# Start-up of the bottom MLP: dense input transposed straight to 16 partitions, first layer fed from it by loop-dependent slices, bias loads split in two groups

A Trainium2 kernel in raw Bass, reviewed for correctness before it was run.

## The reference

~~~python
import numpy as np
import jax
import jax.numpy as jnp
def _softmax(x, axis=-1):
    return jax.nn.softmax(x, axis=axis)
def _gelu(x):
    return jax.nn.gelu(x, approximate=True)
def _silu(x):
    return jax.nn.silu(x)
def _sigmoid(x):
    return jax.nn.sigmoid(x)
def _layernorm(x, axis=-1, eps=1e-05):
    m = jnp.mean(x, axis=axis, keepdims=True)
    v = jnp.var(x, axis=axis, keepdims=True)
    return (x - m) / jnp.sqrt(v + eps)
def _scatter_add(tgt, idx, src, axis=0):
    return tgt.at[idx].add(src)
def _segment_sum(src, seg, n):
    return jax.ops.segment_sum(src, seg, n)
kernel_name = 'mk_rec_standalone_d1_rec_r8_8bbeec'
def setup_inputs(seed: int=0):
    np.random.seed(seed)
    _w = jnp.asarray
    def _rec_inputs():
        import jax
        import jax.numpy as jnp
        _rk = jax.random.key(seed)
        r_numerical = 8.7408e-05 + 1.0001 * jax.random.normal(jax.random.fold_in(_rk, 1), (2048, 13), jnp.float32)
        r_cat_features = jnp.stack([jax.random.randint(jax.random.fold_in(jax.random.fold_in(_rk, 2), 0), (2048,), 2, 12500, jnp.int32), jax.random.randint(jax.random.fold_in(jax.random.fold_in(_rk, 2), 1), (2048,), 1, 99999, jnp.int32), jax.random.randint(jax.random.fold_in(jax.random.fold_in(_rk, 2), 2), (2048,), 0, 12500, jnp.int32), jax.random.randint(jax.random.fold_in(jax.random.fold_in(_rk, 2), 3), (2048,), 0, 12500, jnp.int32), jax.random.randint(jax.random.fold_in(jax.random.fold_in(_rk, 2), 4), (2048,), 10, 99997, jnp.int32), jax.random.randint(jax.random.fold_in(jax.random.fold_in(_rk, 2), 5), (2048,), 0, 99993, jnp.int32), jax.random.randint(jax.random.fold_in(jax.random.fold_in(_rk, 2), 6), (2048,), 2, 99999, jnp.int32), jax.random.randint(jax.random.fold_in(jax.random.fold_in(_rk, 2), 7), (2048,), 1, 99995, jnp.int32), jax.random.randint(jax.random.fold_in(jax.random.fold_in(_rk, 2), 8), (2048,), 0, 12500, jnp.int32), jax.random.randint(jax.random.fold_in(jax.random.fold_in(_rk, 2), 9), (2048,), 2, 99999, jnp.int32), jax.random.randint(jax.random.fold_in(jax.random.fold_in(_rk, 2), 10), (2048,), 0, 99999, jnp.int32), jax.random.randint(jax.random.fold_in(jax.random.fold_in(_rk, 2), 11), (2048,), 6, 99999, jnp.int32), jax.random.randint(jax.random.fold_in(jax.random.fold_in(_rk, 2), 12), (2048,), 0, 99999, jnp.int32), jax.random.randint(jax.random.fold_in(jax.random.fold_in(_rk, 2), 13), (2048,), 3, 99996, jnp.int32), jax.random.randint(jax.random.fold_in(jax.random.fold_in(_rk, 2), 14), (2048,), 0, 99999, jnp.int32), jax.random.randint(jax.random.fold_in(jax.random.fold_in(_rk, 2), 15), (2048,), 3, 99997, jnp.int32), jax.random.randint(jax.random.fold_in(jax.random.fold_in(_rk, 2), 16), (2048,), 0, 99999, jnp.int32), jax.random.randint(jax.random.fold_in(jax.random.fold_in(_rk, 2), 17), (2048,), 0, 99998, jnp.int32), jax.random.randint(jax.random.fold_in(jax.random.fold_in(_rk, 2), 18), (2048,), 10, 99997, jnp.int32), jax.random.randint(jax.random.fold_in(jax.random.fold_in(_rk, 2), 19), (2048,), 0, 99999, jnp.int32), jax.random.randint(jax.random.fold_in(jax.random.fold_in(_rk, 2), 20), (2048,), 0, 12500, jnp.int32), jax.random.randint(jax.random.fold_in(jax.random.fold_in(_rk, 2), 21), (2048,), 1, 12500, jnp.int32), jax.random.randint(jax.random.fold_in(jax.random.fold_in(_rk, 2), 22), (2048,), 1, 99997, jnp.int32), jax.random.randint(jax.random.fold_in(jax.random.fold_in(_rk, 2), 23), (2048,), 2, 12500, jnp.int32), jax.random.randint(jax.random.fold_in(jax.random.fold_in(_rk, 2), 24), (2048,), 1, 12500, jnp.int32), jax.random.randint(jax.random.fold_in(jax.random.fold_in(_rk, 2), 25), (2048,), 2, 99995, jnp.int32)], axis=1)
        return (r_numerical, r_cat_features)
    r_numerical, r_cat_features = _rec_inputs()
    def _L0_rec_setup():
        import jax, jax.numpy as jnp
        import numpy as np
        B = 4096
        NUM_DENSE = 13
        PAD_DENSE = 16
        T = 26
        V = 12500
        E = 128
        BOTTOM_DIMS = [512, 256, 128]
        TOP_DIMS = [1024, 1024, 512, 256, 1]
        N_FEAT = T + 1
        PAIR = N_FEAT * (N_FEAT - 1) // 2
        TOP_IN = PAIR + E
        TOP_PAD = 480
        def _glorot(key, fan_in, fan_out):
            s = np.sqrt(2.0 / (fan_in + fan_out))
            return jax.random.normal(key, (fan_in, fan_out), jnp.float32) * s
        key = jax.random.key(seed)
        ks = jax.random.split(key, 32)
        inp = {'numerical': jax.random.normal(ks[0], (B, NUM_DENSE), jnp.float32), 'cat_features': jax.random.randint(ks[1], (B, T), 0, V, jnp.int32), 'emb_tables': jax.random.normal(ks[2], (T, V, E), jnp.float32) * 0.01}
        d_in = PAD_DENSE
        for i, d in enumerate(BOTTOM_DIMS):
            inp[f'bw{i}'] = _glorot(ks[3 + 2 * i], d_in, d)
            inp[f'bb{i}'] = jax.random.normal(ks[4 + 2 * i], (d,), jnp.float32) * np.sqrt(1.0 / d)
            d_in = d
        d_in = TOP_PAD
        for i, d in enumerate(TOP_DIMS):
            inp[f'tw{i}'] = _glorot(ks[12 + 2 * i], d_in, d)
            inp[f'tb{i}'] = jax.random.normal(ks[13 + 2 * i], (d,), jnp.float32) * np.sqrt(1.0 / d)
            d_in = d
        return inp
    _L0_rec_all = _L0_rec_setup()
    _L0_rec_in = {k: v for k, v in _L0_rec_all.items() if k in ('emb_tables', 'bw0', 'bb0', 'bw1', 'bb1', 'bw2', 'bb2', 'tw0', 'tb0', 'tw1', 'tb1', 'tw2', 'tb2', 'tw3', 'tb3', 'tw4', 'tb4')}
    del _L0_rec_all
    return {'r_numerical': r_numerical, 'r_cat_features': r_cat_features, 'L0_rec_emb_tables': _L0_rec_in['emb_tables'], 'L0_rec_bw0': _L0_rec_in['bw0'], 'L0_rec_bb0': _L0_rec_in['bb0'], 'L0_rec_bw1': _L0_rec_in['bw1'], 'L0_rec_bb1': _L0_rec_in['bb1'], 'L0_rec_bw2': _L0_rec_in['bw2'], 'L0_rec_bb2': _L0_rec_in['bb2'], 'L0_rec_tw0': _L0_rec_in['tw0'], 'L0_rec_tb0': _L0_rec_in['tb0'], 'L0_rec_tw1': _L0_rec_in['tw1'], 'L0_rec_tb1': _L0_rec_in['tb1'], 'L0_rec_tw2': _L0_rec_in['tw2'], 'L0_rec_tb2': _L0_rec_in['tb2'], 'L0_rec_tw3': _L0_rec_in['tw3'], 'L0_rec_tb3': _L0_rec_in['tb3'], 'L0_rec_tw4': _L0_rec_in['tw4'], 'L0_rec_tb4': _L0_rec_in['tb4']}
def reference(r_numerical, r_cat_features, L0_rec_emb_tables, L0_rec_bw0, L0_rec_bb0, L0_rec_bw1, L0_rec_bb1, L0_rec_bw2, L0_rec_bb2, L0_rec_tw0, L0_rec_tb0, L0_rec_tw1, L0_rec_tb1, L0_rec_tw2, L0_rec_tb2, L0_rec_tw3, L0_rec_tb3, L0_rec_tw4, L0_rec_tb4):
    import jax
    import jax.numpy as jnp
    def _L0_rec_ref(numerical, cat_features, emb_tables, bw0, bb0, bw1, bb1, bw2, bb2, tw0, tb0, tw1, tb1, tw2, tb2, tw3, tb3, tw4, tb4):
        import jax, jax.numpy as jnp
        import numpy as np
        B = 4096
        NUM_DENSE = 13
        PAD_DENSE = 16
        T = 26
        V = 12500
        E = 128
        BOTTOM_DIMS = [512, 256, 128]
        TOP_DIMS = [1024, 1024, 512, 256, 1]
        N_FEAT = T + 1
        PAIR = N_FEAT * (N_FEAT - 1) // 2
        TOP_IN = PAIR + E
        TOP_PAD = 480
        def _glorot(key, fan_in, fan_out):
            s = np.sqrt(2.0 / (fan_in + fan_out))
            return jax.random.normal(key, (fan_in, fan_out), jnp.float32) * s
        b = numerical.shape[0]
        x = jnp.pad(numerical, ((0, 0), (0, PAD_DENSE - NUM_DENSE)))
        for w, bias in ((bw0, bb0), (bw1, bb1), (bw2, bb2)):
            x = jax.nn.relu(x @ w + bias)
        bottom_out = x
        emb_out = jax.vmap(lambda tab, idx: tab[idx], in_axes=(0, 1), out_axes=1)(emb_tables, cat_features)
        feats = jnp.concatenate([bottom_out[:, None, :], emb_out], axis=1)
        Z = jnp.einsum('bnd,bmd->bnm', feats, feats)
        iu, ju = jnp.triu_indices(N_FEAT, k=1)
        pair = Z[:, iu, ju]
        x = jnp.concatenate([bottom_out, pair, jnp.zeros((b, TOP_PAD - TOP_IN), feats.dtype)], axis=1)
        tops = ((tw0, tb0), (tw1, tb1), (tw2, tb2), (tw3, tb3), (tw4, tb4))
        for i, (w, bias) in enumerate(tops):
            x = x @ w + bias
            if i < len(tops) - 1:
                x = jax.nn.relu(x)
        return x
    y = _L0_rec_ref(r_numerical, r_cat_features, L0_rec_emb_tables, L0_rec_bw0, L0_rec_bb0, L0_rec_bw1, L0_rec_bb1, L0_rec_bw2, L0_rec_bb2, L0_rec_tw0, L0_rec_tb0, L0_rec_tw1, L0_rec_tb1, L0_rec_tw2, L0_rec_tb2, L0_rec_tw3, L0_rec_tb3, L0_rec_tw4, L0_rec_tb4)
    return y
_drawn_inputs = setup_inputs
def setup_inputs(seed=0):
    import zlib
    import numpy as np
    out = dict(_drawn_inputs(seed))
    spreads = {}
    factors = {}
    for name, (base, spread) in spreads.items():
        noise = np.random.default_rng([zlib.crc32(name.encode()), seed]).standard_normal(out[name].shape)
        drawn = base * np.exp(spread * noise) if base else spread * noise
        out[name] = jnp.asarray(drawn.astype(out[name].dtype))
    for name, factor in factors.items():
        out[name] = (out[name] * factor).astype(out[name].dtype)
    return out
~~~

## The kernel before

This version passed the check below.

~~~python
from contextlib import ExitStack
import concourse.bass as bass
from concourse import mybir
P = 128
F32 = mybir.dt.float32
F32R = mybir.dt.float32r
I32 = mybir.dt.int32
U32 = mybir.dt.uint32
ALU = mybir.AluOpType
ACT = mybir.ActivationFunctionType
CH = 256
BATCH = 64
CUTS = (0, 4, 7, 10, 13)
PAIR_D, PAIR_M = 13, 9
XEND = 1
XSTEP = 2
LASTPACE = 0.8
PACE = 0.9
AHEAD = 8
def dlrm(nc, x, cat, emb, bw, bb, tw, tb, pair_rows, out):
    S, ND = x.shape
    T, V, E = emb.shape
    F = T + 1
    NCH, NB = S // CH, S // BATCH
    G = CH // 4
    GPB = BATCH * T // P
    STEPS = CH // 16
    NI = S * T // P
    IR = NI // 4
    D0, D1, D2 = (w.shape[1] for w in bw)
    KB = bw[0].shape[0]
    H0, H1, H2, H3, _ = (w.shape[1] for w in tw)
    KX = tw[0].shape[0]
    D, MT = PAIR_D, PAIR_M
    XK = [P, MT * D, MT * D, MT * D + 1]
    assert E == P and D2 == P and KX == sum(XK) and F == 2 * D + 1 == 3 * MT
    assert GPB == CUTS[-1] and GPB * P == BATCH * T
    assert (26 * IR) % 26 == 0 and (P * IR) % T == 0
    with ExitStack() as ctx:
        def sb(name, shape, dt=F32):
            return ctx.enter_context(nc.sbuf_tensor(name, shape, dt))
        def psum(name, shape):
            return ctx.enter_context(nc.psum_tensor(name, shape, F32))
        def sem(name):
            return ctx.enter_context(nc.semaphore(name))
        unit = 512
        NU = (4 * H0 + 8 * H1 + 8 * H2 + 4 * H3) // unit
        w_hi = sb("w_hi", [P, NU * unit], F32R)
        w_lo = sb("w_lo", [P, NU * unit], F32R)
        w_last = sb("w_last", [P, 2])
        base = [0, 4 * H0, 4 * H0 + 8 * H1, 4 * H0 + 8 * H1 + 8 * H2]
        b_bot = sb("b_bot", [P, (D0 + D1 + D2) // P])
        b_top = sb("b_top", [P, (H0 + H1 + H2 + H3) // P])
        b_last = sb("b_last", [1, 1])
        ident = sb("ident", [P, P])
        idx = sb("idx", [P, NI], I32)
        pair_idx = sb("pair_idx", [P, 3], I32)
        idx_now = sb("idx_now", [P, 2, GPB], I32)
        offs = sb("offs", [P, GPB])
        offs_t = sb("offs_t", [P, GPB])
        bottom = sb("bottom", [P, S])
        rows = sb("rows", [P, GPB, E])
        feat = sb("feat", [P, BATCH, 32])
        gram = sb("gram", [P, F, G])
        act_f = sb("act_f", [P, 2, CH])
        stage = sb("stage", [P, 2, unit])
        ybuf = sb("ybuf", [1, CH])
        with nc.sbuf_tensor("early", [P, 7936], F32) as early:
            xT = early[:, 0:S]
            wb0 = early[:, S:S + P]
            x_now = early[:, S + P:S + P + CH]
            wb1 = early[:, S + 512:S + 1536].rearrange("p (k n) -> p k n", k=4)
            wb2 = early[:, S + 1536:S + 1792].rearrange("p (k n) -> p k n", k=2)
            x1 = early[:, S + 1792:S + 2816].rearrange("p (t n) -> p t n", t=4)
            x2 = early[:, S + 2816:S + 3328].rearrange("p (t n) -> p t n", t=2)
            early_slot = [early[:, S + 3328 + k * unit:S + 3328 + (k + 1) * unit] for k in range(5)]
            slots = [early_slot[4], act_f[:].rearrange("p a n -> p (a n)"), stage[:, 0, :], stage[:, 1, :]] + \
                early_slot[0:4]
            pair_slots = [stage[:].rearrange("p a n -> p (a n)"), early[:, S + 3328:S + 3328 + 2 * unit],
                          early[:, S + 3328 + 2 * unit:S + 3328 + 4 * unit]]
        arena = sb("arena", [P, 6144], F32R)
        xin = sb("xin", [P, 2, 4, CH], F32R)
        h0 = arena[:, 0:4096].rearrange("p (a t n) -> p a t n", a=2, t=8)
        h1 = arena[:, 4096:6144].rearrange("p (a t n) -> p a t n", a=2, t=4)
        h2 = h0[:, :, 4:8]
        h3 = stage[:, 0, :].rearrange("p (t n) -> p t n", t=2)
        rows_flat = rows[:].rearrange("p i e -> p (i e)")
        cat_i = rows_flat[0:IR, 0:512].bitcast(I32)
        cat_f = rows_flat[0:IR, 512:1024]
        cat_w = rows_flat[0:IR, 1024:1536]
        gram_flat = gram[:].rearrange("p f g -> p (f g)")
        x_raw = gram_flat[:, 0:16 * ND].rearrange("p (b d) -> p b d", d=ND)
        x_pad = bottom[:].rearrange("p (b r d) -> p b r d", r=4, d=32)
        FW = F + D
        Z = nc.dram_tensor("gram_scratch", (4, 32 * FW * G), F32, kind="Internal").ap()
        Z_out = Z.rearrange("j (m f g) -> (j m) f g", m=32, f=FW)
        Z_in = Z[:, 0:F * (FW + 1) * G].rearrange("j (m d g) -> m d j g", m=F, d=FW + 1)
        ps_t = psum("ps_t", [P, 2, 512])
        ps_g = psum("ps_g", [P, 2, 512])
        ps_m = psum("ps_m", [P, 2, 512])
        ps_a = psum("ps_a", [P, 2, 512])
        const_done = sem("const_done")
        zero_done = sem("zero_done")
        cat_in = sem("cat_in")
        x_loaded = sem("x_loaded")
        wb_in = sem("wb_in")
        bias_in = sem("bias_in")
        cat_step = sem("cat_step")
        offs_step = sem("offs_step")
        idx_turned = sem("idx_turned")
        idx_ready = sem("idx_ready")
        idx_copied = sem("idx_copied")
        steps_begun = sem("steps_begun")
        x_padded = sem("x_padded")
        x_now_ready = sem("x_now_ready")
        x_turned = sem("x_turned")
        xT_step = sem("xT_step")
        stage_in = [sem(f"stage_in{i}") for i in range(len(slots))]
        w_split = sem("w_split")
        w_high = sem("w_high")
        gathered = [sem(f"gathered{i}") for i in range(4)]
        rows_turned = sem("rows_turned")
        feat_ready = sem("feat_ready")
        gram_done = sem("gram_done")
        gram_out = sem("gram_out")
        z_written = sem("z_written")
        z_wrapped = sem("z_wrapped")
        pair_idx_in = sem("pair_idx_in")
        pair_weights = [sem(f"pair_weights{i}") for i in range(3)]
        pairs_in = [sem(f"pairs_in{i}") for i in range(3)]
        x_high = sem("x_high")
        x_ready = sem("x_ready")
        bot_mm = sem("bot_mm")
        bot_ev = sem("bot_ev")
        mlp_mm = sem("mlp_mm")
        mlp_ev = sem("mlp_ev")
        h_high = sem("h_high")
        h_split = sem("h_split")
        l2_step = sem("l2_step")
        y_out = sem("y_out")
        PRE = 3
        OUTS = ([("L0", m) for m in range(PRE, 8)] + [("L1", m) for m in range(8)] +
                [("L2", m) for m in range(4)] + [("N0", m) for m in range(PRE)] +
                [("L3", m) for m in range(2)] + [("L4", 0)])
        NO = len(OUTS)
        SPLIT = [o for o in OUTS if o[0] in ("L0", "L1", "L2", "N0")]
        NS = len(SPLIT)
        MM = [o for o in OUTS if o[0] in ("L0", "L1", "N0", "L3")]
        NM = len(MM)
        assert NS % 2 == 0 and NM % 2 == 0
        def out_no(c, o):
            return PRE + c * NO + OUTS.index(o) + 1
        def split_no(c, o):
            return PRE + c * NS + SPLIT.index(o) + 1
        def half(o, of):
            return (PRE + of.index(o)) % 2
        def body_order(pace):
            items = [(("L0", m), 1.28) for m in range(PRE, 8)]
            for m in range(8):
                items.append((("L1", m), 2.56))
                if m == 1:
                    items.append((("X", 0), 0.0))
                if m:
                    items.append((("A", m - 1), 1.28))
            items.append((("A", 7), 1.28))
            for k in range(3):
                items.insert(len(items) - XEND - k * XSTEP, (("X", 3 - k), 0.0))
            items += [(("N0", m), 1.28) for m in range(PRE)]
            items += [(("L3", m), 1.28) for m in range(2)] + [(("L4", 0), 0.85)]
            whole = sum(t for _, t in items)
            order, at, n = [], 0.0, 0
            for o, t in items:
                while n < STEPS and (at >= (n + 0.5) * pace * whole / STEPS and n < STEPS - 1 or o[0] == "L4"):
                    order.append(("prep", n))
                    n += 1
                order.append(o)
                at += t
            return order
        ORDER, LAST_ORDER = body_order(PACE), body_order(LASTPACE)
        LEFT = STEPS - AHEAD
        def body_items(last, preps):
            for o in LAST_ORDER if preps == LEFT else ORDER:
                if last and o[0] in ("N0", "X"):
                    continue
                if o[0] == "prep" and o[1] > preps:
                    continue
                yield o
        def lead_parts(i, k, first):
            if first:
                return [(1, (range(0, 4), range(4, 5), range(5, 6), range(6, 7))[k])]
            return [(i * 2 + k // 2, (range(0, 5), range(5, 7))[k % 2])]
        def bottom_bank(i):
            return (ps_m, ps_a)[i // 2 % 2][:, i % 2, 0:CH]
        block = ctx.enter_context(nc.Block())
        def jg(ap):
            return ap.rearrange("p (g j) -> p j g", j=4)
        @block.sync
        def _(sp):
            sp.dma_start(cat_i, cat.rearrange("s t -> (s t)").rearrange("(b a q) -> a b q", a=IR, q=P))\
                .then_inc(cat_in, 16)
            sp.dma_start(pair_idx[:], pair_rows).then_inc(pair_idx_in, 16)
            sp.dma_start(x_raw, x.rearrange("(p b) d -> p b d", b=16)).then_inc(x_loaded, 16)
            for i in range(4):
                sp.dma_start(wb0[32 * i:32 * i + KB], bw[0][:, i * P:(i + 1) * P]).then_inc(wb_in, 16)
            sp.dma_start(wb1, bw[1].rearrange("(k p) n -> p k n", p=P)).then_inc(wb_in, 16)
            sp.dma_start(wb2, bw[2].rearrange("(k p) n -> p k n", p=P)).then_inc(wb_in, 16)
            ctx.enter_context(nc.allow_non_contiguous_dma(reason="biases and last weights, once"))
            col = 0
            for b in bb:
                n = b.shape[0] // P
                sp.dma_start(b_bot[:, col:col + n], b.rearrange("(k p) -> p k", p=P)).then_inc(bias_in, 16)
                col += n
            col = 0
            for b in tb[:4]:
                n = b.shape[0] // P
                sp.dma_start(b_top[:, col:col + n], b.rearrange("(k p) -> p k", p=P)).then_inc(bias_in, 16)
                col += n
            sp.dma_start(b_last[:], tb[4].rearrange("(a b) -> a b", a=1)).then_inc(bias_in, 16)
            sp.dma_start(w_last[:], tw[4].rearrange("(k p) n -> p (k n)", p=P)).then_inc(bias_in, 16)
            for u in range(2):
                sp.dma_start(slots[u], tw[0][0:P, u * unit:(u + 1) * unit]).then_inc(stage_in[u], 16)
            u = len(slots)
            for w in tw[1:4]:
                K, N = w.shape
                per = min(N, unit)
                step = unit // per
                for k in range(0, K // P, step):
                    for n in range(0, N, per):
                        sp.wait_ge(w_split, u - len(slots) + 1)
                        src = w[k * P:(k + step) * P, n:n + per].rearrange("(k p) n -> p k n", k=step)
                        dst = slots[u % len(slots)].rearrange("p (k n) -> p k n", k=step)
                        sp.dma_start(dst, src).then_inc(stage_in[u % len(slots)], 16)
                        u += 1
            assert u == NU
            def relayout(c, first=False):
                sp.wait_ge(gram_out, (c + 1) * STEPS)
                if not first:
                    for k in range(3):
                        sp.wait_ge(pairs_in[k], c * 64)
                sp.dma_start(Z_out[:, 0:F], gram[:]).then_inc(z_written, 16)
                sp.dma_start(Z_out[:, F:FW], gram[:, 0:D]).then_inc(z_wrapped, 16)
                if first:
                    sp.wait_ge(w_split, NU)
                else:
                    sp.wait_ge(mlp_mm, out_no(c - 1, ("L0", 7)))
                sp.wait_ge(z_written, (c + 1) * 16)
                sp.wait_ge(z_wrapped, (c + 1) * 16)
                for k in range(3):
                    for j in range(4):
                        sp.dma_start(xin[0:MT * D, 1, 1 + k, j * G:(j + 1) * G].bitcast(F32),
                                     Z_in[k * MT:(k + 1) * MT, 1:D + 1, j]).then_inc(pairs_in[k], 16)
            relayout(0, True)
            with sp.Fori(0, NCH - 1) as c:
                relayout(c + 1)
            sp.wait_ge(y_out, NCH * 16 + 16)
        @block.gpsimd
        def _(pool):
            nc.gpsimd.memset(bottom[:].rearrange("p (a d) -> p a d", d=32)[:, :, ND:], 0.0)\
                .then_inc(zero_done, 1)
            nc.gpsimd.iota(idx_now[:, 0, :], [[-2, GPB]], base=T, channel_multiplier=1).then_inc(const_done, 1)
            nc.gpsimd.memset(ident[:], 0.0).then_inc(zero_done, 1)
            pool.wait_ge(zero_done, 2)
            nc.gpsimd.affine_select(out=ident[:], in_=ident[:], compare_op=ALU.not_equal, fill=1.0, base=0,
                                    pattern=[[-1, P]], channel_multiplier=1).then_inc(const_done, 1)
            pool.wait_ge(const_done, 2)
            nc.gpsimd.memset(xin[96:128, 1, 3, :].bitcast(F32), 0.0).then_inc(zero_done, 1)
            pool.wait_ge(zero_done, 3)
            nc.gpsimd.memset(feat[:, :, F:], 0.0).then_inc(zero_done, 1)
            table = emb.rearrange("t v e -> (t v) e")
            pool.wait_ge(pair_idx_in, 16)
            for k in range(3):
                nc.gpsimd.indirect_dma_start(pair_slots[k], None, tw[0],
                                             bass.IndirectOffsetOnAxis(ap=pair_idx[:, k:k + 1].bitcast(U32), axis=0))\
                    .then_inc(pair_weights[k], 16)
            pool.wait_ge(idx_ready, 1)
            def batch(b, side, first=False):
                nc.gpsimd.tensor_copy(idx_now[:, side, :], idx[:, bass.ds(b * GPB, GPB)]).then_inc(idx_copied, 1)
                pool.wait_ge(idx_copied, b + 1)
                for k in range(4):
                    if not first:
                        pool.wait_ge(rows_turned, (b - 1) * 4 + k + 1)
                    pool.sem_inc(steps_begun, 1)
                    for i in range(CUTS[k], CUTS[k + 1]):
                        nc.gpsimd.indirect_dma_start(
                            rows[:, i, :], None, table,
                            bass.IndirectOffsetOnAxis(ap=idx_now[:, side, i:i + 1].bitcast(U32), axis=0),
                        ).then_inc(gathered[k], 16)
            batch(0, 0, True)
            batch(1, 1)
            with pool.Fori(1, NB // 2) as i:
                batch(i * 2, 0)
                batch(i * 2 + 1, 1)
        @block.scalar
        def _(act):
            def gram_quad(n, col, side):
                act.wait_ge(gram_done, n + 1)
                last = nc.scalar.copy(gram[:, :, bass.ds(col, 4)],
                                      ps_g[:, side, 0:4 * F].rearrange("p (g f) -> p f g", g=4))
                last.then_inc(gram_out, 1)
            xTv = xT.rearrange("d (p b) -> d b p", b=16)
            act.wait_ge(zero_done, 1)
            act.wait_ge(x_loaded, 16)
            nc.scalar.copy(x_pad[:, :, :, 0:ND], x_raw.unsqueeze(2).to_broadcast([P, 16, 4, ND]))\
                .then_inc(x_padded, 1)
            for k in range(4):
                act.wait_ge(x_turned, k + 1)
                nc.scalar.copy(xTv[:, 4 * k:4 * k + 4, :],
                               (ps_t, ps_g)[k // 2][:, k % 2, :].rearrange("d (b p) -> d b p", b=4))\
                    .then_inc(xT_step, 1)
            act.wait_ge(bias_in, 9 * 16)
            act.sem_inc(y_out, 16)
            def dense_chunk(c):
                nc.scalar.copy(x_now, xT[:, bass.ds(c * CH, CH)]).then_inc(x_now_ready, 1)
            def bottom_part(c, tiles):
                for i in tiles:
                    if i == 0:
                        dense_chunk(c)
                    act.wait_ge(bot_mm, c * 7 + i + 1)
                    dst = x1[:, i, :] if i < 4 else x2[:, i - 4, :] if i < 6 else bottom[:, bass.ds(c * CH, CH)]
                    nc.scalar.activation(dst, bottom_bank(i), ACT.Relu,
                                         bias=b_bot[:, i:i + 1]).then_inc(bot_ev, 1)
            def lead(i, first=False):
                for k in range(4):
                    if not (first and k == 0):
                        gram_quad(i * 4 + k - 1, i * 16 + 4 * k - 4, (k - 1) % 2)
                    for c, tiles in lead_parts(i, k, first):
                        bottom_part(c, tiles)
            act.wait_ge(xT_step, 4)
            bottom_part(0, range(7))
            lead(0, True)
            with act.Fori(1, 4) as i:
                lead(i)
            for n in range(STEPS - 1, STEPS + AHEAD - 1):
                if n == STEPS:
                    act.wait_ge(z_written, 16)
                    act.wait_ge(z_wrapped, 16)
                gram_quad(n, 4 * (n % STEPS), n % 2)
            def to_split(o, c, src, bias, no=None):
                if no is None:
                    act.wait_ge(h_split, split_no(c, o) - 2)
                    slot = half(o, SPLIT)
                else:
                    if no >= 2:
                        act.wait_ge(h_split, no - 1)
                    slot = no % 2
                nc.scalar.activation(act_f[:, slot, :], src, ACT.Relu, bias=b_top[:, bias:bias + 1])\
                    .then_inc(mlp_ev, 1)
            for m in range(PRE):
                act.wait_ge(mlp_mm, m + 1)
                to_split(None, 0, ps_m[:, m % 2, 0:CH], m, m)
            def body(c, last, preps):
                for o in body_items(last, preps):
                    kind, m = o
                    if kind == "prep":
                        q = (AHEAD + m - 1) % STEPS
                        if q == 0:
                            act.wait_ge(z_written, (c + 2) * 16)
                            act.wait_ge(z_wrapped, (c + 2) * 16)
                        gram_quad((c + 1) * STEPS + AHEAD + m - 1, 4 * q, q % 2)
                    elif kind in ("L0", "N0", "L1"):
                        act.wait_ge(mlp_mm, out_no(c, o))
                        to_split(o, c, ps_m[:, half(o, MM), 0:CH], m + (8 if kind == "L1" else 0))
                    elif o == ("A", 7):
                        for t in range(4):
                            act.wait_ge(mlp_mm, out_no(c, ("L2", t | 1)))
                            to_split(("L2", t), c, ps_a[:, t // 2, (t % 2) * CH:(t % 2 + 1) * CH], 16 + t)
                    elif kind == "L3":
                        act.wait_ge(mlp_mm, out_no(c, o) - 3 * last)
                        nc.scalar.activation(h3[:, m, :], ps_m[:, half(o, MM) ^ last, 0:CH], ACT.Relu,
                                             bias=b_top[:, 20 + m:21 + m]).then_inc(mlp_ev, 1)
                    elif kind == "L4":
                        act.wait_ge(mlp_mm, out_no(c, o) - 3 * last)
                        act.wait_ge(y_out, c * 16 + 16)
                        nc.scalar.activation(ybuf[0:1, :].rearrange("p (g j) -> p j g", j=4),
                                             ps_a[0:1, 0, 0:CH].rearrange("p (j g) -> p j g", j=4),
                                             ACT.Identity, bias=b_last[0:1, 0:1]).then_inc(mlp_ev, 1)
                        act.wait_ge(mlp_ev, out_no(c, o) - 3 * last)
                        act.dma_start(out[bass.ds(c * CH, CH), :].rearrange("s o -> o s"), ybuf[0:1, :])\
                            .then_inc(y_out, 16)
            with act.Fori(0, NCH - 2) as c:
                body(c, 0, STEPS)
            body(NCH - 2, 0, LEFT)
            body(NCH - 1, 1, -1)
        @block.vector
        def _(dve):
            dve.wait_ge(const_done, 1)
            nc.vector.tensor_copy(offs[:], idx_now[:, 0, :]).then_inc(offs_step, 1)
            step = 1
            for t in (4 * T, 2 * T, T):
                dve.wait_ge(offs_step, step)
                nc.vector.tensor_scalar(offs_t[:], offs[:], float(t), -float(t), ALU.is_ge, ALU.mult)\
                    .then_inc(offs_step, 1)
                dve.wait_ge(offs_step, step + 1)
                nc.vector.tensor_tensor(offs[:], offs[:], offs_t[:], ALU.add).then_inc(offs_step, 1)
                step += 2
            dve.wait_ge(offs_step, step)
            nc.vector.tensor_scalar(offs[:], offs[:], float(V), None, ALU.mult).then_inc(offs_step, 1)
            dve.wait_ge(cat_in, 16)
            nc.vector.tensor_scalar(cat_w, cat_i, 0.0, float(V), ALU.is_lt, ALU.mult).then_inc(cat_step, 1)
            dve.wait_ge(cat_step, 1)
            nc.vector.tensor_tensor(cat_f, cat_i, cat_w, ALU.add).then_inc(cat_step, 1)
            dve.wait_ge(cat_step, 2)
            nc.vector.tensor_scalar(cat_f, cat_f, 0.0, float(V - 1), ALU.max, ALU.min).then_inc(cat_step, 1)
            dve.wait_ge(idx_turned, 1)
            dve.wait_ge(offs_step, step + 1)
            nc.vector.tensor_tensor(idx[:].rearrange("p (c k) -> p c k", k=GPB),
                                    ps_m[:, 0, 0:NI].rearrange("p (c k) -> p c k", k=GPB),
                                    offs[:].unsqueeze(1).to_broadcast([P, NI // GPB, GPB]),
                                    ALU.add).then_inc(idx_ready, 1)
            def split(high, low, src, high_done, no, done):
                nc.vector.tensor_copy(high, src).then_inc(high_done, 1)
                dve.wait_ge(high_done, no)
                nc.vector.tensor_tensor(low, src, high.bitcast(F32), ALU.subtract).then_inc(done, 1)
            def weights(units):
                for u, s, turn, first in units:
                    if first and s >= 2:
                        dve.wait_ge(pair_weights[s // 2 - 1], 16)
                    else:
                        dve.wait_ge(stage_in[s], turn * 16 + 16 * (s < 2))
                    cols = bass.ds(u * unit, unit)
                    split(w_hi[:, cols], w_lo[:, cols], slots[s], w_high, u + 1, w_split)
            def features(n, b, k, first=False):
                at, end = P * CUTS[k], P * CUTS[k + 1]
                if not first:
                    dve.wait_ge(gram_done, n - 2)
                s0, s1 = -(-at // T), -(-end // T)
                cols = feat[:, :, 0:F]
                nc.vector.tensor_copy(cols[:, s0:s1, 0], bottom[:, bass.ds(b * BATCH + s0, s1 - s0)])
                dve.wait_ge(rows_turned, n + 1)
                src = ps_t[:, k % 2, 0:end - at]
                last = None
                if at % T:
                    m = T - at % T
                    nc.vector.tensor_copy(cols[:, s0 - 1, F - m:F], src[:, 0:m])
                whole = end // T - s0
                m = s0 * T - at
                last = nc.vector.tensor_copy(cols[:, s0:s0 + whole, 1:F],
                                             src[:, m:m + whole * T].rearrange("p (s f) -> p s f", f=T))
                m += whole * T
                if m < end - at:
                    last = nc.vector.tensor_copy(cols[:, s1 - 1, 1:1 + end - at - m], src[:, m:end - at])
                last.then_inc(feat_ready, 1)
            def lead(i, first=False):
                if first:
                    dve.wait_ge(bot_ev, 7)
                for k in range(4):
                    features(i * 4 + k, i, k, first)
                    weights([(i * 8 + s, s, i, first) for s in (2 * k, 2 * k + 1)])
            lead(0, True)
            with dve.Fori(1, 4) as i:
                lead(i)
            weights([(u, u % 8, u // 8, False) for u in range(32, NU)])
            dve.wait_ge(bot_ev, 14)
            for n in range(STEPS, STEPS + AHEAD):
                features(n, n // 4, n % 4)
            def layer_input(c, k, first=False):
                if k == 0:
                    if first:
                        dve.wait_ge(bot_ev, 7 * NCH)
                    else:
                        dve.wait_ge(mlp_mm, out_no(c - 1, ("L0", 7)))
                    view = lambda ap: ap.rearrange("p (j g) -> p j g", j=4)
                    split(view(xin[:, 0, 0, :]), view(xin[:, 1, 0, :]),
                          bottom[:, bass.ds(c * CH, CH)].rearrange("p (g j) -> p j g", j=4),
                          x_high, c * 4 + 1, x_ready)
                else:
                    dve.wait_ge(pairs_in[k - 1], (c + 1) * 64)
                    rows_k = XK[k]
                    raw = xin[0:rows_k, 1, k, :]
                    nc.vector.tensor_copy(xin[0:rows_k, 0, k, :], raw.bitcast(F32)).then_inc(x_high, 1)
                    dve.wait_ge(x_high, c * 4 + k + 1)
                    nc.vector.tensor_tensor(raw, raw.bitcast(F32), xin[0:rows_k, 0, k, :].bitcast(F32),
                                            ALU.subtract).then_inc(x_ready, 1)
            def h_tile(dst, t, slot, no):
                dve.wait_ge(h_split_src[0], no[0])
                split(dst[:, 0, t, :], dst[:, 1, t, :], act_f[:, slot, :], h_high, no[1], h_split)
            h_split_src = [mlp_ev]
            for k in range(4):
                layer_input(0, k, True)
            for m in range(PRE):
                h_tile(h0, m, m % 2, (m + 1, m + 1))
            def body(c, last, preps):
                for o in body_items(last, preps):
                    kind, m = o
                    if kind == "prep":
                        if m < preps:
                            features((c + 1) * STEPS + AHEAD + m, c * 4 + 4 + (AHEAD + m) // 4, (AHEAD + m) % 4)
                    elif kind == "X":
                        layer_input(c + 1, m)
                    elif kind in ("L0", "N0", "L1"):
                        h_tile(h1 if kind == "L1" else h0, m % 4 if kind == "L1" else m, half(o, SPLIT),
                               (out_no(c, o), split_no(c, o)))
                    elif o == ("A", 7):
                        for t in range(4):
                            o2 = ("L2", t)
                            h_tile(h2, t, half(o2, SPLIT), (out_no(c, o2), split_no(c, o2)))
            with dve.Fori(0, NCH - 2) as c:
                body(c, 0, STEPS)
            body(NCH - 2, 0, LEFT)
            body(NCH - 1, 1, -1)
        @block.tensor
        def _(pe):
            pe.wait_ge(const_done, 2)
            pe.wait_ge(cat_step, 3)
            for b in range(4):
                last = nc.tensor.transpose(ps_m[:, 0, b * IR:(b + 1) * IR], cat_f[:, b * P:(b + 1) * P],
                                           ident[0:IR, 0:IR])
            last.then_inc(idx_turned, 1)
            pe.wait_ge(x_padded, 1)
            for k in range(4):
                ps = (ps_t, ps_g)[k // 2]
                for b in range(4):
                    last = nc.tensor.transpose(ps[:, k % 2, b * P:(b + 1) * P],
                                               x_pad[:, 4 * k + b].rearrange("p r d -> p (r d)"),
                                               ident[:])
                last.then_inc(x_turned, 1)
            def product(acc, whi, wlo, xhi, xlo, start, stop, shared=False):
                nc.tensor.matmul(acc, whi, xhi, start=start, stop=False, skip_group_check=shared)
                nc.tensor.matmul(acc, whi, xlo, start=False, stop=False, skip_group_check=shared)
                return nc.tensor.matmul(acc, wlo, xhi, start=False, stop=stop, skip_group_check=shared)
            def bottom_part(c, tiles, first=False):
                for i in tiles:
                    if i < 4:
                        if i == 0:
                            if not first:
                                pe.wait_ge(bot_ev, c * 7)
                            pe.wait_ge(x_now_ready, c + 1)
                        last = nc.tensor.matmul(bottom_bank(i), wb0[32 * i:32 * i + KB], x_now[32 * i:32 * i + KB],
                                                start=True, stop=True, tile_position=(32 * i, 0))
                    elif i < 6:
                        for k in range(4):
                            pe.wait_ge(bot_ev, c * 7 + (k + 1 if i == 4 else 4))
                            last = nc.tensor.matmul(bottom_bank(i), wb1[:, k, (i - 4) * P:(i - 3) * P], x1[:, k, :],
                                                    start=k == 0, stop=k == 3)
                    else:
                        for k in range(2):
                            pe.wait_ge(bot_ev, c * 7 + 5 + k)
                            last = nc.tensor.matmul(bottom_bank(i), wb2[:, k, :], x2[:, k, :],
                                                    start=k == 0, stop=k == 1)
                    last.then_inc(bot_mm, 1)
            def turn(n, b, k, first=False):
                if not first:
                    pe.wait_ge(feat_ready, n - 1)
                pe.wait_ge(gathered[k], (b + 1) * (16 * (CUTS[k + 1] - CUTS[k])))
                for i in range(CUTS[k], CUTS[k + 1]):
                    a = P * (i - CUTS[k])
                    last = nc.tensor.transpose(ps_t[:, k % 2, a:a + P], rows[:, i, :], ident[:])
                last.then_inc(rows_turned, 1)
            def gram_products(n, k, first=False):
                pe.wait_ge(feat_ready, n + 1)
                if not first:
                    pe.wait_ge(gram_out, n - 1)
                for g in range(4):
                    for j in range(4):
                        one = feat[:, 16 * k + 4 * g + j, :]
                        last = nc.tensor.matmul(ps_g[32 * j:32 * j + 32, k % 2, g * F:(g + 1) * F],
                                                one, one[:, 0:F], start=True, stop=True,
                                                tile_position=(0, 32 * j))
                last.then_inc(gram_done, 1)
            pe.wait_ge(wb_in, 6 * 16)
            pe.wait_ge(xT_step, 4)
            pe.wait_ge(idx_ready, 1)
            pe.wait_ge(zero_done, 4)
            def lead(i, first=False):
                for k in range(4):
                    if not (first and k == 0):
                        gram_products(i * 4 + k - 1, (k - 1) % 4, first and k < 3)
                    turn(i * 4 + k, i, k, first and k < 2)
                    for c, tiles in lead_parts(i, k, first):
                        bottom_part(c, tiles)
            bottom_part(0, range(7), True)
            lead(0, True)
            with pe.Fori(1, 4) as i:
                lead(i)
            for n in range(STEPS, STEPS + AHEAD):
                gram_products(n - 1, (n - 1) % 4)
                turn(n, n // 4, n % 4)
            def layer(acc, layer_no, N, m, tiles, x, ready=None):
                for k in range(tiles):
                    if ready is not None:
                        ready(k)
                    K = XK[k] if layer_no == 0 else P
                    cols = slice(base[layer_no] + k * N + m * P, base[layer_no] + k * N + (m + 1) * P)
                    last = product(acc, w_hi[0:K, cols], w_lo[0:K, cols], x[0:K, 0, k, :], x[0:K, 1, k, :],
                                   k == 0, k == tiles - 1)
                return last
            pe.wait_ge(w_split, NU)
            for m in range(PRE):
                if m >= 2:
                    pe.wait_ge(mlp_ev, m - 1)
                layer(ps_m[:, m % 2, 0:CH], 0, H0, m, 4, xin,
                      (lambda k: pe.wait_ge(x_ready, k + 1)) if m == 0 else None).then_inc(mlp_mm, 1)
            def body(c, last_body, preps):
                for o in body_items(last_body, preps):
                    kind, m = o
                    if kind in ("L0", "L1", "N0", "L3"):
                        j = MM.index(o) - 3 * (last_body and kind == "L3")
                        side = (PRE + j) % 2
                        acc = ps_m[:, side, 0:CH]
                        pe.wait_ge(mlp_ev, out_no(c, MM[j - 2]) if j >= 2 else out_no(c - 1, OUTS[j - 2]))
                    if kind == "prep":
                        n = (c + 1) * STEPS + AHEAD + m
                        k = (AHEAD + m) % 4
                        gram_products(n - 1, (k - 1) % 4)
                        if m < preps:
                            turn(n, c * 4 + 4 + (AHEAD + m) // 4, k)
                    elif kind == "L0":
                        layer(acc, 0, H0, m, 4, xin).then_inc(mlp_mm, 1)
                    elif kind == "N0":
                        layer(acc, 0, H0, m, 4, xin,
                              (lambda k: pe.wait_ge(x_ready, (c + 1) * 4 + k + 1)) if m == 0 else None)\
                            .then_inc(mlp_mm, 1)
                    elif kind == "L1":
                        def h0_ready(k):
                            if k == 0:
                                pe.wait_ge(h_split, split_no(c, ("L0", PRE)) - 1)
                            elif k >= PRE:
                                pe.wait_ge(h_split, split_no(c, ("L0", k)))
                        layer(acc, 1, H1, m, 8, h0, h0_ready if m == 0 else None).then_inc(mlp_mm, 1)
                    elif kind == "A":
                        if m == 0:
                            pe.wait_ge(mlp_ev, out_no(c - 1, ("L4", 0)))
                        pe.wait_ge(h_split, split_no(c, ("L1", m)))
                        for t in range(4):
                            cols = slice(base[2] + m * H2 + t * P, base[2] + m * H2 + (t + 1) * P)
                            last = product(ps_a[:, t // 2, (t % 2) * CH:(t % 2 + 1) * CH], w_hi[:, cols],
                                           w_lo[:, cols], h1[:, 0, m % 4, :], h1[:, 1, m % 4, :],
                                           m == 0 and t % 2 == 0, m == 7, shared=True)
                            if m == 7:
                                last.then_inc(mlp_mm, 1)
                    elif kind == "L3":
                        layer(acc, 3, H3, m, 4, h2,
                              (lambda k: pe.wait_ge(h_split, split_no(c, ("L2", k)))) if m == 0 else None)\
                            .then_inc(mlp_mm, 1)
                    elif kind == "L4":
                        pe.wait_ge(mlp_ev, out_no(c, ("L3", 1)) - 3 * last_body)
                        for k in range(2):
                            last = nc.tensor.matmul(ps_a[0:1, 0, 0:CH], w_last[:, k:k + 1], h3[:, k, :],
                                                    start=k == 0, stop=k == 1)
                        last.then_inc(mlp_mm, 1)
            with pe.Fori(0, NCH - 2) as c:
                body(c, 0, STEPS)
            body(NCH - 2, 0, LEFT)
            body(NCH - 1, 1, -1)
_INS = ["r_numerical", "r_cat_features", "L0_rec_emb_tables"] + \
    [f"L0_rec_b{p}{i}" for p in "wb" for i in range(3)] + [f"L0_rec_t{p}{i}" for p in "wb" for i in range(5)]
def kernel(**inputs):
    import numpy as np
    import concourse.bacc as bacc
    from concourse.bass_utils import run_bass_kernel_spmd as run
    nc = bacc.Bacc("TRN2", target_bir_lowering=False, num_devices=1)
    arrays, aps = {}, []
    for name in _INS:
        a = np.ascontiguousarray(inputs[name])
        arrays[f"in_{name}"] = a
        aps.append(nc.dram_tensor(f"in_{name}", a.shape, mybir.dt.from_np(a.dtype), kind="ExternalInput").ap())
    F = inputs["L0_rec_emb_tables"].shape[0] + 1
    pair_rows = np.full((P, 3), inputs["L0_rec_tw0"].shape[0] - 1, np.int32)
    for m in range(F):
        for d in range(1, PAIR_D + 1):
            i, j = sorted((m, (m + d) % F))
            pair_rows[m % PAIR_M * PAIR_D + d - 1, m // PAIR_M] = P + i * F - i * (i + 1) // 2 + j - i - 1
    arrays["in_pair_rows"] = pair_rows
    order = nc.dram_tensor("in_pair_rows", pair_rows.shape, I32, kind="ExternalInput").ap()
    x, cat, emb = aps[:3]
    out = nc.dram_tensor("out_y", (x.shape[0], 1), F32, kind="ExternalOutput").ap()
    dlrm(nc, x, cat, emb, aps[3:6], aps[6:9], aps[9:14], aps[14:19], order, out)
    return run(nc, [arrays], core_ids=[0]).results[0]["out_y"]
~~~

## The change

The change shortens the path to the first bottom-layer matmul. The dense input is no longer replicated four times and row-tiled. Each 13-column block is transposed straight from `x_raw` and copied into `xT[0:ND]`, the last three rows of `xT[0:16]` stay zero, and TensorE reads each chunk of it without the `x_now` copy. `wb0` becomes one 16-row load, and ScalarE waits only for the three bottom biases before it starts, with the top biases and last weights loaded after the weight stream under their own semaphore.

~~~diff
--- before.py
+++ after.py
@@ -27,9 +27,8 @@
     STEPS = CH // 16
     NI = S * T // P
     IR = NI // 4
     D0, D1, D2 = (w.shape[1] for w in bw)
-    KB = bw[0].shape[0]
     H0, H1, H2, H3, _ = (w.shape[1] for w in tw)
     KX = tw[0].shape[0]
     D, MT = PAIR_D, PAIR_M
     XK = [P, MT * D, MT * D, MT * D + 1]
@@ -66,10 +65,9 @@
         stage = sb("stage", [P, 2, unit])
         ybuf = sb("ybuf", [1, CH])
         with nc.sbuf_tensor("early", [P, 7936], F32) as early:
             xT = early[:, 0:S]
-            wb0 = early[:, S:S + P]
-            x_now = early[:, S + P:S + P + CH]
+            wb0 = early[0:16, S:S + D0]
             wb1 = early[:, S + 512:S + 1536].rearrange("p (k n) -> p k n", k=4)
             wb2 = early[:, S + 1536:S + 1792].rearrange("p (k n) -> p k n", k=2)
             x1 = early[:, S + 1792:S + 2816].rearrange("p (t n) -> p t n", t=4)
             x2 = early[:, S + 2816:S + 3328].rearrange("p (t n) -> p t n", t=2)
@@ -89,9 +87,8 @@
         cat_f = rows_flat[0:IR, 512:1024]
         cat_w = rows_flat[0:IR, 1024:1536]
         gram_flat = gram[:].rearrange("p f g -> p (f g)")
         x_raw = gram_flat[:, 0:16 * ND].rearrange("p (b d) -> p b d", d=ND)
-        x_pad = bottom[:].rearrange("p (b r d) -> p b r d", r=4, d=32)
         FW = F + D
         Z = nc.dram_tensor("gram_scratch", (4, 32 * FW * G), F32, kind="Internal").ap()
         Z_out = Z.rearrange("j (m f g) -> (j m) f g", m=32, f=FW)
         Z_in = Z[:, 0:F * (FW + 1) * G].rearrange("j (m d g) -> m d j g", m=F, d=FW + 1)
@@ -104,16 +101,16 @@
         cat_in = sem("cat_in")
         x_loaded = sem("x_loaded")
         wb_in = sem("wb_in")
         bias_in = sem("bias_in")
+        top_bias_in = sem("top_bias_in")
         cat_step = sem("cat_step")
         offs_step = sem("offs_step")
         idx_turned = sem("idx_turned")
         idx_ready = sem("idx_ready")
         idx_copied = sem("idx_copied")
         steps_begun = sem("steps_begun")
-        x_padded = sem("x_padded")
-        x_now_ready = sem("x_now_ready")
+        tiles_begun = sem("tiles_begun")
         x_turned = sem("x_turned")
         xT_step = sem("xT_step")
         stage_in = [sem(f"stage_in{i}") for i in range(len(slots))]
         w_split = sem("w_split")
@@ -199,25 +196,17 @@
             sp.dma_start(cat_i, cat.rearrange("s t -> (s t)").rearrange("(b a q) -> a b q", a=IR, q=P))\
                 .then_inc(cat_in, 16)
             sp.dma_start(pair_idx[:], pair_rows).then_inc(pair_idx_in, 16)
             sp.dma_start(x_raw, x.rearrange("(p b) d -> p b d", b=16)).then_inc(x_loaded, 16)
-            for i in range(4):
-                sp.dma_start(wb0[32 * i:32 * i + KB], bw[0][:, i * P:(i + 1) * P]).then_inc(wb_in, 16)
-            sp.dma_start(wb1, bw[1].rearrange("(k p) n -> p k n", p=P)).then_inc(wb_in, 16)
-            sp.dma_start(wb2, bw[2].rearrange("(k p) n -> p k n", p=P)).then_inc(wb_in, 16)
+            sp.dma_start(wb0, bw[0]).then_inc(wb_in, 16)
             ctx.enter_context(nc.allow_non_contiguous_dma(reason="biases and last weights, once"))
             col = 0
             for b in bb:
                 n = b.shape[0] // P
                 sp.dma_start(b_bot[:, col:col + n], b.rearrange("(k p) -> p k", p=P)).then_inc(bias_in, 16)
                 col += n
-            col = 0
-            for b in tb[:4]:
-                n = b.shape[0] // P
-                sp.dma_start(b_top[:, col:col + n], b.rearrange("(k p) -> p k", p=P)).then_inc(bias_in, 16)
-                col += n
-            sp.dma_start(b_last[:], tb[4].rearrange("(a b) -> a b", a=1)).then_inc(bias_in, 16)
-            sp.dma_start(w_last[:], tw[4].rearrange("(k p) n -> p (k n)", p=P)).then_inc(bias_in, 16)
+            sp.dma_start(wb1, bw[1].rearrange("(k p) n -> p k n", p=P)).then_inc(wb_in, 16)
+            sp.dma_start(wb2, bw[2].rearrange("(k p) n -> p k n", p=P)).then_inc(wb_in, 16)
             for u in range(2):
                 sp.dma_start(slots[u], tw[0][0:P, u * unit:(u + 1) * unit]).then_inc(stage_in[u], 16)
             u = len(slots)
             for w in tw[1:4]:
@@ -231,8 +220,15 @@
                         dst = slots[u % len(slots)].rearrange("p (k n) -> p k n", k=step)
                         sp.dma_start(dst, src).then_inc(stage_in[u % len(slots)], 16)
                         u += 1
             assert u == NU
+            col = 0
+            for b in tb[:4]:
+                n = b.shape[0] // P
+                sp.dma_start(b_top[:, col:col + n], b.rearrange("(k p) -> p k", p=P)).then_inc(top_bias_in, 16)
+                col += n
+            sp.dma_start(b_last[:], tb[4].rearrange("(a b) -> a b", a=1)).then_inc(top_bias_in, 16)
+            sp.dma_start(w_last[:], tw[4].rearrange("(k p) n -> p (k n)", p=P)).then_inc(top_bias_in, 16)
             def relayout(c, first=False):
                 sp.wait_ge(gram_out, (c + 1) * STEPS)
                 if not first:
                     for k in range(3):
@@ -254,10 +250,9 @@
                 relayout(c + 1)
             sp.wait_ge(y_out, NCH * 16 + 16)
         @block.gpsimd
         def _(pool):
-            nc.gpsimd.memset(bottom[:].rearrange("p (a d) -> p a d", d=32)[:, :, ND:], 0.0)\
-                .then_inc(zero_done, 1)
+            nc.gpsimd.memset(xT[0:16], 0.0).then_inc(zero_done, 1)
             nc.gpsimd.iota(idx_now[:, 0, :], [[-2, GPB]], base=T, channel_multiplier=1).then_inc(const_done, 1)
             nc.gpsimd.memset(ident[:], 0.0).then_inc(zero_done, 1)
             pool.wait_ge(zero_done, 2)
             nc.gpsimd.affine_select(out=ident[:], in_=ident[:], compare_op=ALU.not_equal, fill=1.0, base=0,
@@ -296,26 +291,19 @@
                 act.wait_ge(gram_done, n + 1)
                 last = nc.scalar.copy(gram[:, :, bass.ds(col, 4)],
                                       ps_g[:, side, 0:4 * F].rearrange("p (g f) -> p f g", g=4))
                 last.then_inc(gram_out, 1)
-            xTv = xT.rearrange("d (p b) -> d b p", b=16)
+            xTv = xT[0:ND].rearrange("d (p b) -> d b p", b=16)
             act.wait_ge(zero_done, 1)
-            act.wait_ge(x_loaded, 16)
-            nc.scalar.copy(x_pad[:, :, :, 0:ND], x_raw.unsqueeze(2).to_broadcast([P, 16, 4, ND]))\
-                .then_inc(x_padded, 1)
             for k in range(4):
                 act.wait_ge(x_turned, k + 1)
                 nc.scalar.copy(xTv[:, 4 * k:4 * k + 4, :],
-                               (ps_t, ps_g)[k // 2][:, k % 2, :].rearrange("d (b p) -> d b p", b=4))\
+                               (ps_t, ps_g)[k // 2][0:ND, k % 2, :].rearrange("d (b p) -> d b p", b=4))\
                     .then_inc(xT_step, 1)
-            act.wait_ge(bias_in, 9 * 16)
+            act.wait_ge(bias_in, 3 * 16)
             act.sem_inc(y_out, 16)
-            def dense_chunk(c):
-                nc.scalar.copy(x_now, xT[:, bass.ds(c * CH, CH)]).then_inc(x_now_ready, 1)
             def bottom_part(c, tiles):
                 for i in tiles:
-                    if i == 0:
-                        dense_chunk(c)
                     act.wait_ge(bot_mm, c * 7 + i + 1)
                     dst = x1[:, i, :] if i < 4 else x2[:, i - 4, :] if i < 6 else bottom[:, bass.ds(c * CH, CH)]
                     nc.scalar.activation(dst, bottom_bank(i), ACT.Relu,
                                          bias=b_bot[:, i:i + 1]).then_inc(bot_ev, 1)
@@ -324,9 +312,8 @@
                     if not (first and k == 0):
                         gram_quad(i * 4 + k - 1, i * 16 + 4 * k - 4, (k - 1) % 2)
                     for c, tiles in lead_parts(i, k, first):
                         bottom_part(c, tiles)
-            act.wait_ge(xT_step, 4)
             bottom_part(0, range(7))
             lead(0, True)
             with act.Fori(1, 4) as i:
                 lead(i)
@@ -344,8 +331,9 @@
                         act.wait_ge(h_split, no - 1)
                     slot = no % 2
                 nc.scalar.activation(act_f[:, slot, :], src, ACT.Relu, bias=b_top[:, bias:bias + 1])\
                     .then_inc(mlp_ev, 1)
+            act.wait_ge(top_bias_in, 6 * 16)
             for m in range(PRE):
                 act.wait_ge(mlp_mm, m + 1)
                 to_split(None, 0, ps_m[:, m % 2, 0:CH], m, m)
             def body(c, last, preps):
@@ -505,14 +493,13 @@
             for b in range(4):
                 last = nc.tensor.transpose(ps_m[:, 0, b * IR:(b + 1) * IR], cat_f[:, b * P:(b + 1) * P],
                                            ident[0:IR, 0:IR])
             last.then_inc(idx_turned, 1)
-            pe.wait_ge(x_padded, 1)
+            pe.wait_ge(x_loaded, 16)
             for k in range(4):
                 ps = (ps_t, ps_g)[k // 2]
                 for b in range(4):
-                    last = nc.tensor.transpose(ps[:, k % 2, b * P:(b + 1) * P],
-                                               x_pad[:, 4 * k + b].rearrange("p r d -> p (r d)"),
+                    last = nc.tensor.transpose(ps[0:ND, k % 2, b * P:(b + 1) * P], x_raw[:, 4 * k + b, :],
                                                ident[:])
                 last.then_inc(x_turned, 1)
             def product(acc, whi, wlo, xhi, xlo, start, stop, shared=False):
                 nc.tensor.matmul(acc, whi, xhi, start=start, stop=False, skip_group_check=shared)
@@ -520,14 +507,13 @@
                 return nc.tensor.matmul(acc, wlo, xhi, start=False, stop=stop, skip_group_check=shared)
             def bottom_part(c, tiles, first=False):
                 for i in tiles:
                     if i < 4:
-                        if i == 0:
-                            if not first:
-                                pe.wait_ge(bot_ev, c * 7)
-                            pe.wait_ge(x_now_ready, c + 1)
-                        last = nc.tensor.matmul(bottom_bank(i), wb0[32 * i:32 * i + KB], x_now[32 * i:32 * i + KB],
-                                                start=True, stop=True, tile_position=(32 * i, 0))
+                        if i == 0 and not first:
+                            pe.wait_ge(bot_ev, c * 7)
+                        pe.sem_inc(tiles_begun, 1)
+                        last = nc.tensor.matmul(bottom_bank(i), wb0[:, i * P:(i + 1) * P],
+                                                xT[0:16, bass.ds(c * CH, CH)], start=True, stop=True)
                     elif i < 6:
                         for k in range(4):
                             pe.wait_ge(bot_ev, c * 7 + (k + 1 if i == 4 else 4))
                             last = nc.tensor.matmul(bottom_bank(i), wb1[:, k, (i - 4) * P:(i - 3) * P], x1[:, k, :],
@@ -556,9 +542,9 @@
                         last = nc.tensor.matmul(ps_g[32 * j:32 * j + 32, k % 2, g * F:(g + 1) * F],
                                                 one, one[:, 0:F], start=True, stop=True,
                                                 tile_position=(0, 32 * j))
                 last.then_inc(gram_done, 1)
-            pe.wait_ge(wb_in, 6 * 16)
+            pe.wait_ge(wb_in, 3 * 16)
             pe.wait_ge(xT_step, 4)
             pe.wait_ge(idx_ready, 1)
             pe.wait_ge(zero_done, 4)
             def lead(i, first=False):
~~~

## The check

The check is the build for the chip, then a run in the instruction-level simulator with its race detector on. The run must end, and the outputs must be finite and agree with the reference within bounds. The ways it can end:

A. it passes
B. a data race: two accesses to the same memory (SBUF, PSUM or DRAM) that nothing orders, a PSUM bank conflict among them
C. a semaphore race: a wait that different increments can meet, or an increment or clear that is not ordered with a wait and can change what the wait sees
D. deadlock or hang: instructions wait on each other for ever, whether the build finds the cycle, the simulator stops, or the run times out
E. NaN or inf turns up in an output or on the way
F. wrong values: finite, but they differ from the reference by more than the check allows
G. a read of memory that was never written or still holds another tile's data, or an access out of bounds
H. the build refuses the kernel: no space, an operand or instruction that the hardware rules do not allow, or a check of the builder such as low-precision accumulation
I. the chip stops the program with an error

## The review, before the run

**`xT`, 16 rows.** Pool writes all 16 rows with `nc.gpsimd.memset(xT[0:16], 0.0)`. ScalarE then overwrites rows 0–12 through `xTv = xT[0:ND]...`, after `act.wait_ge(zero_done, 1)`. The xT memset is Pool's first `zero_done` increment and the ident memset its second, in the same order as the old `bottom` memset. TensorE reads after `pe.wait_ge(xT_step, 4)` and `pe.wait_ge(zero_done, 4)`, so rows 13–15 are zeros and no row is unwritten. `zero_done` still totals 4.

**Reuse of `early`.** `arena` and `xin` lie over it: `h0` covers columns 0–4095, which include `xT` (0–2047) and `wb0` (2048–2559). DVE first writes `h0` after `dve.wait_ge(bot_ev, 7 * NCH)`. That value, 56, follows every bottom matmul through `bot_mm`, ScalarE and `bot_ev`. TensorE's new direct reads of `xT` are therefore finished. `wb1` starts at S+512, exactly where `wb0` ends.

**`x_raw` in `gram`.** The reader is now TensorE, behind `pe.wait_ge(x_loaded, 16)`. ScalarE overwrites `gram` only after its four `x_turned` waits and a `gram_done` wait. The load, the transposes and the overwrite are thus chained.

**Transposes.** The input is [128, 13], the identity [128, 128] and the output `ps[0:ND, ...]` is [13, 128]. Four blocks fill one 512-column bank. Column p of block 4k+b goes to `xT[d, 16p+4k+b]`, which matches `"(p b) d -> p b d"`. Later writers of `ps_t` and `ps_g` come after `xT_step` 4.

**First-layer matmuls.** `wb0[:, i*P:(i+1)*P]` is [16, 128] and the moving slice is [16, 256]. Both start at partition 0 and both are fp32. The largest offset is 7·256, which ends at 2048. Tiles 0–3 use four separate banks. Reuse by the next chunk waits for `bot_ev >= c * 7`, and tiles 4–6 keep their waits. The first chunk follows `idx_ready`, so the index data in `ps_m` has been read.

**Removed `x_now`.** Its copy and its `x_now_ready` wait leave together. Nothing rewrites `xT` during the lead, so no handshake is missing. ScalarE no longer reads `xT`, so dropping its `xT_step` wait is harmless.

**Removed `bottom` memset.** The memset of `bottom` served as padding only. Every real column is written by tile 6 before DVE reads it, after `bot_ev` 7, 14 and 56.

**Load counts.** `wb_in` has three loads and a wait for 48. `bias_in` has three and a wait for 48. `top_bias_in` has four + `b_last` + `w_last` = six and a wait for 96. Each wait asks for the full total, so no partial mix of DMA increments can satisfy it. TensorE reads `w_last` only after an `mlp_ev` that ScalarE raises past its `top_bias_in` wait, so that ordering is transitive and sound.

**Deadlock.** NU = 34 and slots = 8, so SP's last weight wait is `w_split >= 26`. DVE reaches that in the lead, which needs bottom biases and weights but not the top biases. SP then issues the six loads and enters `relayout(0, True)`. ScalarE waits for `top_bias_in` only after the lead and its extra gram steps. No cycle appears. `act.sem_inc(y_out, 16)` is unchanged.

**`tiles_begun`.** It is incremented four times per chunk, 32 in all, and is never waited on, like `steps_begun`. It gives the loop-dependent `bot_ev` wait its own instruction to sit on.

**Numerics.** The products are the same fp32 ones with the same zero padding. The fp32 transpose only moves data.

**Least trusted place.** `xT[0:16, bass.ds(c * CH, CH)]` is TensorE's first operand with a loop-dependent address; every other TensorE operand is static. ScalarE and DVE already use such slices. The partition start stays static, and the offset is a multiple of 1024 bytes, so alignment holds. A refusal by the builder is the main remaining risk, with the 13-column transpose a smaller one.

Chances: A 86%, B 2%, C 2%, D 2%, E 1%, F 1%, G 1%, H 4%, I 1%.

Forecast: A

## The result

The version passed the check.

## Why

No earlier try and no run with a part left out is shown. The explanation below is read from the code and agrees with the pass; every broken variant named is not run.

**`xT` and its three zero rows.** `nc.gpsimd.memset(xT[0:16], 0.0)` writes all 16 rows. ScalarE overwrites rows 0–12 only after `act.wait_ge(zero_done, 1)`, and that memset is Pool's first `zero_done` increment. TensorE reads rows 0–15 after `pe.wait_ge(xT_step, 4)` and `pe.wait_ge(zero_done, 4)`. Without the memset, rows 13–15 would be unwritten, and the 16-row product would make a read of memory that was never written. ScalarE's own wait is not the sole order between memset and copy: the transposes behind `x_turned` wait for `const_done` of 2, and Pool issues the `affine_select` that raises it after `pool.wait_ge(zero_done, 2)`, which needs the `xT` memset done.

**Sample order.** The load splits samples as `"(p b) d -> p b d"`. The view `xT[0:ND].rearrange("d (p b) -> d b p", b=16)` puts column p of block b back at 16p+b. Swapping p and b in one of the two would pair samples with other samples' dense rows, a finite but wrong result.

**The direct read of `xT`.** `x_now` gave TensorE a fixed address. Now `xT[0:16, bass.ds(c * CH, CH)]` depends on the loop for chunks 2–7, where `c` is `i * 2 + k // 2`. The last slice is columns 1792–2047, which ends exactly at S. The pass shows that the builder accepts such a moving operand here.

**Bottom banks after the handshake went.** With `x_now_ready` removed, `pe.wait_ge(bot_ev, c * 7)` alone holds back a new chunk. Tile 6 of the old chunk has already waited for `bot_ev` of `c * 7 + 6`, with `c` the old chunk, so tiles 4 and 5 have left both `ps_m` banks. Tile 6 itself sits in `ps_a` bank 0, which tile 2 of the next chunk writes. Without the kept wait, nothing would order that write after ScalarE's read.

**Reuse of `early`.** `h0` covers the columns of `xT` and `wb0`. DVE writes `h0` only after `dve.wait_ge(bot_ev, 7 * NCH)`, which is 56, so all eight chunks have been read. TensorE's direct reads fall under the same wait as the old copies.

**Split load counts.** `wb_in` gets three loads against 48, `bias_in` three against 48, `top_bias_in` six against 96. Each wait asks for the whole sum. The Trainium skill's DMA page, "DMA: Bandwidth & Descriptors", says that only the full count means that all data has landed. Keeping the old `9 * 16` on `bias_in` would hang, since only 48 ever arrives.

**Place of the top loads.** SP issues them after its last weight wait, `w_split` of 26, and before `relayout(0, True)`. DVE passes 26 during its lead, which needs no top bias. Had the loads come after SP's `Fori`, SP would stand in `relayout(1)` waiting for `gram_out` of 32. ScalarE stands at `act.wait_ge(top_bias_in, 6 * 16)` with 23 `gram_out` increments given, so neither would move.

**`w_last`.** TensorE has no wait on its load. It is covered because the last layer waits for an `mlp_ev` that ScalarE raises after its `top_bias_in` wait.

**Not settled.** No run shows whether the start became faster. The purpose of `tiles_begun`, which nothing waits on, is not shown either.

## On a chip

The pass leaves timing and the chip's own results for this path open; no chip run is shown. The Trainium skill's page "SBUF — State Buffer" says that a register-held start address escapes the build's alignment check. By the code, the new TensorE address moves in steps of 1024 bytes, so it stays aligned to fp32.

## The review in hindsight

The forecast was right. What decided it was counting each split load group against its wait (48, 48 and 96), together with following `xT` from memset to copy to matmul and on to `h0` behind `bot_ev` 56. Naming the loop-dependent `xT[0:16, bass.ds(c * CH, CH)]` as the least trusted line was sound: it is the first TensorE operand here with a loop-dependent address, and code reading alone could not show that the builder takes it.

Two points are thin. The review says that `tiles_begun` "gives the loop-dependent `bot_ev` wait its own instruction to sit on". The increment also precedes tiles 1–3 of each chunk, and tile 0 of the first chunk, where no such wait stands in front. The purpose is therefore a guess.

It also says that reuse by the next chunk waits for `bot_ev >= c * 7` without saying which bank needs it. Counting shows that `ps_m` is already free by then and that only `ps_a` bank 0, between tile 6 and the next tile 2, depends on that line.

## What to carry to other kernels

When a staging copy is removed and an engine reads the source directly, list what the copy's handshake also ordered, and find for each bank or buffer the wait that still covers it. When one load group is split in two, recount each semaphore to its full total, and place the later group ahead of any wait that depends on its consumer. When a matrix operand is padded, check that every padded row is written and that both the overwrite and the read come after that write.
